# A change to a kernel

A Trainium2 kernel in raw Bass. Each change is traced through the code before it is run; then its result is given, and at the end why.

## The inputs

From the reference program:

~~~python
kernel_name = 'mk_flamingo_gated_d2_seqx_r4_0f6c3f'
~~~

The reference program's inputs, by name, type and shape:

~~~text
x: float32 [4, 1024, 256]
ctx_1024: float32 [4, 77, 256]
g_xattn: float32 [2]
g_ffn: float32 [2]
L0_xattn_wq: float32 [256, 256]
L0_xattn_bq: float32 [256]
L0_xattn_wk: float32 [256, 256]
L0_xattn_bk: float32 [256]
L0_xattn_wv: float32 [256, 256]
L0_xattn_bv: float32 [256]
L0_xattn_wo: float32 [256, 256]
L0_xattn_bo: float32 [256]
L0_ffn_w1_w: float32 [1024, 256]
L0_ffn_w1_s: float32 [1024]
L0_ffn_w2_w: float32 [1024, 256]
L0_ffn_w2_s: float32 [1024]
L0_ffn_h1_w: float32 [1024, 1024]
L0_ffn_h1_s: float32 [1024]
L0_ffn_h2_w: float32 [1024, 1024]
L0_ffn_h2_s: float32 [1024]
L0_ffn_w3_w: float32 [256, 1024]
L0_ffn_w3_s: float32 [256]
L1_xattn_ln_scale: float32 [256]
L1_xattn_ln_bias: float32 [256]
L1_xattn_Wq: float32 [256, 512]
L1_xattn_Wkv: float32 [256, 1024]
L1_xattn_Wo: float32 [512, 256]
L1_ffn_Wq: float32 [256, 512]
L1_ffn_Wkv: float32 [256, 1024]
L1_ffn_Ws: float32 [256, 8]
L1_ffn_Wo: float32 [8, 64, 256]
L1_ffn_bo: float32 [8, 256]
~~~

## The kernel

This version passes the check below. Parts that the changes do not touch are left out, as marked.

~~~python
from contextlib import ExitStack, contextmanager
import concourse.bass as bass
from concourse import mybir
F32 = mybir.dt.float32
F32R = mybir.dt.float32r
I32 = mybir.dt.int32
ALU = mybir.AluOpType
ACT = mybir.ActivationFunctionType
AX = mybir.AxisListType
P = 128
D = 256
DC = D // P
TOK = 128
PAIR = 2 * TOK
# ... lines 15 to 19 left out
    def sem(name):
        made.append(nc.alloc_semaphore(name=f"{tag}_{name}"))
        return made[-1]
# ... lines 23 to 27 left out
        self.eng, self.sem, self.n = eng, sem, 0
# ... lines 29 to 45 left out
def split_passes(hi_lo_a, hi_lo_b):
    (ah, al), (bh, bl) = hi_lo_a, hi_lo_b
    return ((ah, bh), (ah, bl), (al, bh))
# ... lines 49 to 58 left out
def cross_attention(nc, ident, gate, x_src, x_dst, ctxT, wqT, wkT, wvT, woT, bias, ln2, H, tag):
    B, _, S = ctxT.shape
    HD = wqT.shape[1]
    dh = HD // H
    C = HD // P
    HC = H // C
    G = H // 4
    SCALE = float(dh) ** -0.5
    NP = x_src.shape[0] // PAIR
# ... lines 68 to 77 stand in the diff
        wq_raw = sb("wq_raw", [P, DC, HD])
        wq = [sb("wq_hi", [P, DC, HD], F32R), sb("wq_lo", [P, DC, HD], F32R)]
        wo_raw = sb("wo_raw", [P, C, D])
        wo = [sb("wo_hi", [P, C, D], F32R), sb("wo_lo", [P, C, D], F32R)]
        wk = sb("wk", [P, DC, HD])
        wv = sb("wv", [P, DC, HD])
        cx = sb("cx", [P, DC, S])
# ... lines 85 to 87 left out
        kbias = sb("kbias", [P, C])
        vbias = sb("vbias", [S, HD])
        obias = sb("obias", [P, D])
        ln_sb = sb("ln_sb", [P, 2, DC])
        kt = sb("kt", [P, C, S])
        kt_part = [sb("kt_hi", [P, C, S], F32R), sb("kt_lo", [P, C, S], F32R)]
        kblk = [sb("kblk_hi", [P, C, HC, S], F32R), sb("kblk_lo", [P, C, HC, S], F32R)]
# ... lines 95 to 100 stand in the diff
        xn = sb("xn", [P, 2, 2, D])
        xt = sb("xt", [P, DC, PAIR])
        xt_part = [sb("xt_hi", [P, DC, PAIR], F32R), sb("xt_lo", [P, DC, PAIR], F32R)]
        qt = sb("qt", [P, C, PAIR])
        q_part = [sb("q_hi", [P, 2, C, PAIR], F32R), sb("q_lo", [P, 2, C, PAIR], F32R)]
        prob = sb("prob", [P, 2, H, S])
        negmax = sb("negmax", [P, H])
        rsum = sb("rsum", [P, 2, 2, H])
        rwide = sb("rwide", [P, 2, HD])
        pt = [sb("pt_hi", [P, 2, H, PAIR], F32R), sb("pt_lo", [P, 2, H, PAIR], F32R)]
# ... lines 111 to 116 left out
        ps_o = ctx.enter_context(nc.psum_tensor(f"{tag}_ps_o", [P, C, PAIR], F32))
        ps_m = ctx.enter_context(nc.psum_tensor(f"{tag}_ps_m", [P, 512 * max(1, C // 2)], F32))
        def diag(v):
            step = P + dh
            return [v[0:S, c * HC * P:c * HC * P + HC * step].rearrange("s (j w) -> s j w", w=step)[:, :, 0:dh]
                    for c in range(C)]
        s_w = [sem(f"w{i}") for i in range(6)]
# ... lines 124 to 133 stand in the diff
        qt_raw, q_hi, q_lo = sem("qt_raw"), sem("s_q_hi"), sem("s_q_lo")
        kt_raw, kt_hi, kt_lo, kb_hi, kb_lo = (sem(n) for n in ("s_kt", "s_kt_hi", "s_kt_lo", "s_kb_hi", "s_kb_lo"))
        vt_raw, v_hi, v_lo = sem("s_vt"), sem("s_v_hi"), sem("s_v_lo")
        d_sub, a_exp, d_r = sem("sub"), sem("exp"), sem("r")
        t_hi, t_lo = sem("t_hi"), sem("t_lo")
        r_wide, rt_copied = sem("r_wide"), sem("rt_copied")
        o_raw, o_hi, o_lo, d_fin = sem("o_raw"), sem("s_o_hi"), sem("s_o_lo"), sem("fin")
        own_v, own_a, own_p = sem("own_v"), sem("own_a"), sem("own_p")
        def batches(eng, body, own=None):
# ... lines 143 to 151 left out
        def _(sp):
            def load_x(n, at):
                sp.dma_start(x[:, at % RING, :, :], xs[n]).then_inc(x_in[at % RING], 16)
            def load_ctx(b):
                sp.dma_start(cx[:, :, :], ctxT[b].rearrange("(c p) s -> p c s", p=P)).then_inc(s_ctx, 16)
# ... lines 157 to 161 left out
            if bias:
                bq, bk, bv, bo = bias
                small += [(qbias[:, :], bq),
                          (kbias[:, :], bk),
                          (vbias[:, :], spread(bv.rearrange("(a n) -> a n", a=1), 0, S)),
                          (obias[:, :], spread(bo.rearrange("(a n) -> a n", a=1), 0, P))]
            if ln2:
# ... lines 169 to 204 stand in the diff
                pe.wait_ge(s_ctx, 16 * b + 16)
                for c in range(C):
                    for k in range(DC):
                        mm = pe.matmul(ps_m[:, c * S:(c + 1) * S], wk[:, k, c * P:(c + 1) * P], cx[:, k, :],
                                       start=k == 0, stop=k == DC - 1)
                mm.then_inc(e_k, 1)
            def v_proj():
                for k in range(DC):
                    mm = pe.matmul(ps_m[0:S, 0:HD], cx[:, k, :], wv[:, k, :], start=k == 0, stop=k == DC - 1)
                mm.then_inc(e_v, 1)
            def x_transpose(n, par):
                pe.wait_ge(ln_done, n + 1)
                for c in range(DC):
                    for t in range(2):
                        at = c * PAIR + t * TOK
                        mm = pe.transpose(ps_m[:, at:at + TOK], xn[:, par, t, c * P:(c + 1) * P], ident[:, :])
                mm.then_inc(e_xt, 1)
            def q_proj(n):
# ... lines 223 to 232 left out
            def scores(n, t, T):
                par = (t // 2) % 2
                cols = slice((t % 2) * TOK, (t % 2) * TOK + TOK)
                for g in range(G):
                    per = min(HC, 4)
                    for j in range(4 // per):
                        h = 4 * g + j * per
                        c = h // HC
                        for i, (a, kk) in enumerate(split_passes(q_part, kblk)):
                            mm = pe.matmul(ps_s[:, g, j * per * S:(j + 1) * per * S], a[:, par, c, cols],
# ... lines 243 to 251 stand in the diff
                    for j in range(4):
# ... lines 253 to 269 stand in the diff
                    for t in range(2):
                        at = c * PAIR + t * TOK
                        mm = pe.transpose(ps_m[:, at:at + TOK], rwide[:, t, c * P:(c + 1) * P], ident[:, :])
                mm.then_inc(e_rt, 1)
            def out_proj(n):
# ... lines 275 to 283 left out
                mm.then_inc(e_o, 1)
            pe.wait_ge(s_w[0], 16)
            k_proj(0, 0)
            pe.wait_ge(kt_raw, 1)
            pe.wait_ge(s_w[1], 16)
            v_proj()
            pe.wait_ge(vt_raw, 1)
            x_transpose(0, 0)
            pe.wait_ge(xt_raw, 1)
            pe.wait_ge(w_hi, 2)
            pe.wait_ge(w_lo, 2)
            q_proj(0)
# ... lines 296 to 353 stand in the diff
        def _(act):
            own = Own(act, own_a)
            def x_parts(n):
                act.wait_ge(e_xt, n + 1)
                if not (isinstance(n, int) and n == 0):
# ... lines 359 to 366 left out
                ins.then_inc(xt_raw, 1)
                act.wait_ge(xt_raw, n + 1)
# ... lines 369 to 371 left out
            def q_parts(n, par):
# ... lines 373 to 381 left out
                ins.then_inc(qt_raw, 1)
                act.wait_ge(qt_raw, n + 1)
                act.activation(q_part[0][:, par, :, :], qt[:, :, :], ACT.Copy).then_inc(q_hi, 1)
            def k_parts(b):
# ... lines 386 to 395 left out
                ins.then_inc(kt_raw, 1)
                act.wait_ge(kt_raw, b + 1)
                act.activation(kt_part[0][:, :, :], kt[:, :, :], ACT.Copy).then_inc(kt_hi, 1)
            def v_parts(b, n):
                act.wait_ge(vt_raw, b + 1)
                if n is not None:
                    act.wait_ge(e_pv, n)
# ... lines 403 to 410 stand in the diff
                                   ACT.Copy).then_inc(t_hi, 1)
            def exp(T, t):
                act.wait_ge(d_sub, T + 1)
# ... lines 414 to 423 stand in the diff
            if bias:
                own.step(act.activation(qbias[:, :], qbias[:, :], ACT.Copy, scale=SCALE))
            k_parts(0)
            act.wait_ge(s_zeros, 2)
            v_parts(0, None)
            for i, (hi, raw) in enumerate(((wq, wq_raw), (wo, wo_raw))):
                act.wait_ge(s_w[2 + i], 16)
                act.activation(hi[0][:, :, :], raw[:, :, :], ACT.Copy).then_inc(w_hi, 1)
            x_parts(0)
            q_parts(0, 0)
            def body(b, first):
# ... lines 435 to 467 stand in the diff
            own = Own(pool, own_p)
            own.link(pool.memset(one[:, :], 1.0))
            own.step(pool.memset(head_mask[:, :], 1.0))
            own.step(pool.affine_select(out=head_mask[:, :], in_=head_mask[:, :], compare_op=ALU.is_ge, fill=0.0,
# ... lines 472 to 498 stand in the diff
                                   ALU.subtract).then_inc(xt_lo, 1)
            def q_low(n, par):
                pool.wait_ge(q_hi, n + 1)
                pool.tensor_tensor(q_part[1][:, par, :, :], qt[:, :, :], q_part[0][:, par, :, :],
# ... lines 503 to 508 stand in the diff
                pool.wait_ge(d_r, 2 * n + t + 1)
                if not (isinstance(n, int) and n == 0):
                    pool.wait_ge(e_rt, n)
# ... lines 512 to 521 stand in the diff
                for c in range(C):
                    ins = pool.tensor_tensor(kblk[1][:, c, :, :], spread(kt_part[1][:, c, :].unsqueeze(1), 1, HC),
                                             spread(head_mask[:, :].unsqueeze(2), 2, S), ALU.mult)
                ins.then_inc(kb_lo, 1)
            def v_low(b):
                pool.wait_ge(v_hi, b + 1)
                for c, (hi, lo) in enumerate(zip(diag(vpad[0]), diag(vpad[1]))):
                    ins = pool.tensor_tensor(lo, vt[:, c * P:(c + 1) * P].rearrange("s (j w) -> s j w", w=dh),
# ... lines 530 to 567 stand in the diff
            own = Own(dve, own_v)
            def ln_stats(src, par, done):
                for t in range(2):
                    own.link(dve.bn_stats(stats[:, t, :], src[:, t, :]))
                own.wait()
                for t in range(2):
                    own.link(dve.bn_aggr(mv[:, par, t, :], stats[:, t, :]))
                own.wait()
                rsqrt_guess(own, dve, mv[:, par, :, 1], rs[:, par, 0, :], rs[:, par, 1, :], rs[:, par, 2, :])
                dve.tensor_scalar(rs[:, par, 2, :].bitcast(I32), rs[:, par, 2, :].bitcast(I32), -1, RSQRT_MAGIC,
                                  ALU.mult, ALU.add).then_inc(done, 1)
            def stats_1(n, par, at, times):
                dve.wait_ge(x_in[at], 16 * times)
                if not (isinstance(n, int) and n < 2):
                    dve.wait_ge(ln_done, n - 1)
                ln_stats(x[:, at, :, :], par, stat1)
            def stats_2(n, par):
# ... lines 585 to 590 stand in the diff
                    dve.wait_ge(v_lo, b)
                if bias:
                    dve.tensor_tensor(vt[:, :], ps_m[0:S, 0:HD], vbias[:, :], ALU.add).then_inc(vt_raw, 1)
                else:
                    dve.tensor_copy(vt[:, :], ps_m[0:S, 0:HD]).then_inc(vt_raw, 1)
# ... lines 596 to 603 left out
            sc = ps_s[:, :, 0:4 * S].rearrange("p g (h s) -> p g h s", h=4)
            def shift(T, t):
                dve.wait_ge(e_s, T + 1)
                own.step(dve.tensor_reduce(negmax[:, :].rearrange("p (g h) -> p g h", h=4), sc, AX.X, ALU.max,
                                           negate=True))
                if not (isinstance(T, int) and T < 2):
                    dve.wait_ge(e_t, G * (T - 1))
# ... lines 611 to 618 stand in the diff
                                      ps_t[0:S, g % 2, :].rearrange("s (h q) -> s h q", h=4),
                                      pt[0][0:S, par, 4 * g:4 * g + 4, cols], ALU.subtract).then_inc(t_lo, 1)
            def recip_sum(T, par, t):
# ... lines 622 to 624 left out
            def normalize(n):
                dve.wait_ge(e_pv, n + 1)
                dve.wait_ge(rt_copied, n + 1)
# ... lines 628 to 640 stand in the diff
            own.wait()
            dve.sem_inc(s_zeros, 1)
            stats_1(0, 0, 0, 1)
            for part in pt:
# ... lines 645 to 691 stand in the diff
        self.K = {"w1": w1T.shape[0] // P, "w2": w2T.shape[0] // P, "h1": h1T.shape[0] // P,
                  "h2": h2T.shape[0] // P, "w3": w3T.shape[0] // P}
        self.src = []
        self.at = {}
        col = 0
        for name, w in (("w1", w1T), ("w2", w2T), ("h1", h1T), ("h2", h2T), ("w3", w3T)):
            self.at[name] = (col, w.shape[1])
# ... lines 699 to 704 left out
    def chunk(self, w, name, k, a, b):
        at, width = self.at[name]
        return w[:, at + k * width + a:at + k * width + b]
def feed_forward(nc, ident, gate, x_src, x_dst, fw, w, scales, s3, exact, tag):
    BT = 4
    BLK = BT * TOK
    NB = x_src.shape[0] // BLK
    HC = fw.K["h1"]
    XR = 2
    xs = x_src.rearrange("(n t p) d -> n p t d", t=BT, p=P)
    xd = x_dst.rearrange("(n t p) d -> n p t d", t=BT, p=P)
    ADT = F32R if exact else F32
    PARTS = 2 if exact else 1
    U = 2 * HC
    with semaphores(nc, tag) as sem, ExitStack() as ctx:
        def sb(name, shape, dt=F32):
            return ctx.enter_context(nc.sbuf_tensor(f"{tag}_{name}", shape, dt))
        x = sb("x", [P, XR, BT, D])
        stats = sb("stats", [P, BT, 6])
        mv = sb("mv", [P, BT, 2])
        rs = sb("rs", [P, 4, BT])
        xn = sb("xn", [P, BT, D])
# ... lines 727 to 729 left out
        raw = sb("raw", [P, 2, BLK]) if exact else None
# ... lines 731 to 736 left out
        x_in = [sem(f"x_in{i}") for i in range(XR)]
        x_out = [sem(f"x_out{i}") for i in range(XR)]
        stat, ln, e_xt, xt_raw, xt_hi, xt_lo = (sem(n) for n in ("stat", "ln", "pe_xt", "xt_raw", "s_xt_hi", "s_xt_lo"))
# ... lines 740 to 745 left out
        def blocks(eng, body, own=None, end=NB // XR):
# ... lines 747 to 756 left out
        def _(sp):
            def load(b, at):
                sp.dma_start(x[:, at, :, :], xs[b]).then_inc(x_in[at], 16)
            def body(b, u, i, first, ahead=None):
                if not first:
                    sp.wait_ge(x_out[1 - u], 16 * (i + u))
                load(b + 1 if ahead is None else ahead, 1 - u)
                sp.wait_ge(d_y, 2 * b + 2)
                sp.dma_start(xd[b], x[:, u, :, :]).then_inc(x_out[u], 16)
# ... lines 766 to 770 left out
            for u in range(XR):
                sp.wait_ge(x_out[u], 16 * (NB // XR))
        @block.tensor
        def _(pe):
            def x_transpose(b):
# ... lines 776 to 779 left out
                mm.then_inc(e_xt, 1)
# ... lines 781 to 792 left out
            def body(b, u_, i_, first):
                for j in range(HC):
                    if j == 0:
                        pe.wait_ge(xt_hi if exact else xt_raw, b + 1)
# ... lines 797 to 803 left out
                for u in range(U):
# ... lines 805 to 808 left out
                    if u < HC:
                        ready = (lambda k: ((a_hi if exact else a_raw, HC * b + k + 1), (a_lo, HC * b + k + 1)))
                        product(ps[:, u % 4, :], "h1", u, ha, ready if u == 0 else None).then_inc(e_u, 1)
                    else:
                        ready = (lambda k: ((u_hi if exact else u_raw, U * b + k + 1), (u_lo, U * b + k + 1)))
                        product(ps[:, u % 4, :], "h2", u - HC, hb, ready if u == HC else None).then_inc(e_u, 1)
                pe.wait_ge(xt_raw, b + 1)
# ... lines 816 to 831 left out
        def _(act):
            own = Own(act, own_a)
            def x_out_of_psum(b):
                act.wait_ge(e_xt, b + 1)
                if exact:
                    if not (isinstance(b, int) and b == 0):
                        act.wait_ge(xt_lo, b)
                    act.activation(xt[:, :, :], ps_x[:, :, :], ACT.Copy).then_inc(xt_raw, 1)
                    act.wait_ge(xt_raw, b + 1)
                    act.activation(xt_part[0][:, :, :], xt[:, :, :], ACT.Copy).then_inc(xt_hi, 1)
                else:
                    act.activation(xt_part[0][:, :, :], ps_x[:, :, :], ACT.Copy).then_inc(xt_raw, 1)
            def a_high(b, j):
                if exact:
                    act.wait_ge(a_raw, HC * b + j + 1)
                    act.activation(ha[0][:, j, :], raw[:, j % 2, :], ACT.Copy).then_inc(a_hi, 1)
            x_out_of_psum(0)
            def body(b, u_, i_, first):
# ... lines 850 to 858 left out
                for u in range(U):
# ... lines 860 to 869 left out
                    act.activation(raw[:, u % 2, :], ps[:, u % 4, :], ACT.Gelu, scale=scale).then_inc(u_raw, 1)
                    act.wait_ge(u_raw, U * b + u + 1)
                    act.activation(dst, raw[:, u % 2, :], ACT.Copy).then_inc(u_hi, 1)
# ... lines 873 to 875 left out
        def _(pool):
            own = Own(pool, own_p)
            def layer_norm(b, at):
                pool.wait_ge(stat, b + 1)
                if not (isinstance(b, int) and b == 0):
                    pool.wait_ge(e_xt, b)
# ... lines 882 to 893 left out
            def body(b, u, i, first):
                layer_norm(b + 1, 1 - u)
                x_low(b + 1)
# ... lines 897 to 950 left out
def self_attention(nc, ident, gate, x_src, x_dst, wq_src, wk_src, wv_src, ws_src, wo_src, bo_src, B, H, topk):
    N = x_src.shape[0] // B
    NT = N // TOK
    KC = N // P
    HD = wq_src.shape[1]
# ... lines 956 to 980 left out
        assert slot not in AT
# ... lines 982 to 990 left out
    with semaphores(nc, "E") as sem, ExitStack() as ctx:
        def sb(name, shape, dt=F32):
            return ctx.enter_context(nc.sbuf_tensor(f"E_{name}", shape, dt))
        xp = sb("xp", [P, 2, 2, D])
        stats = sb("stats", [P, 2, 6])
        mv = sb("mv", [P, 2, 2, 2])
        rs = sb("rs", [P, 2, 4, 2])
        xn = sb("xn", [P, 2, 2, D])
# ... lines 999 to 1012 left out
        pt = [sb("pt_hi", [P, 2, KC, PAIR], F32R), sb("pt_lo", [P, 2, KC, PAIR], F32R)]
# ... lines 1014 to 1024 left out
        before, equal = (wwide[:, :, :, :].rearrange("p n t w -> p (n t w)")[:, i * NT * H * H:(i + 1) * NT * H * H]
                         .rearrange("p (t i j) -> p t i j", i=H, j=H) for i in range(2))
# ... lines 1027 to 1033 left out
        ps_o = ctx.enter_context(nc.psum_tensor("E_ps_o", [P, 2, PAIR], F32))
# ... lines 1035 to 1039 left out
        stat, ln = sem("stat"), sem("ln")
        c_hi, c_lo = sem("convert_hi"), sem("convert_lo")
        e_s, e_t, e_pv, e_m = sem("pe_s"), sem("pe_t"), sem("pe_pv"), sem("pe_item")
        m_act, m_dve = sem("item_act"), sem("item_dve")
        d_max, a_exp, t_hi, t_lo = sem("max"), sem("exp"), sem("t_hi"), sem("t_lo")
# ... lines 1045 to 1051 left out
        def batches(eng, body, own=None, waits=True):
# ... lines 1053 to 1107 left out
        def _(pe):
# ... lines 1109 to 1156 left out
            def x_transpose(q, done):
                pe.wait_ge(ln, done)
                for k in range(DC):
                    for t in range(2):
                        at = k * PAIR + t * TOK
# ... lines 1162 to 1170 left out
            def k_proj(n):
                for i, (k, (w, a)) in enumerate((k, x) for k in range(DC) for x in split_passes(wk, xt_part)):
                    mm = pe.matmul(ps_m[:, :], w[:, k, :], a[:, k, n * 512:(n + 1) * 512], start=i == 0,
                                   stop=i == 3 * DC - 1)
                return mm
            def q_proj(j, n):
                for i, (k, (w, a)) in enumerate((k, x) for k in range(DC) for x in split_passes(wq, xt_part)):
                    mm = pe.matmul(ps_m[:, :], w[:, k, j, :], a[:, k, n * 512:(n + 1) * 512], start=i == 0,
                                   stop=i == 3 * DC - 1)
                return mm
            def v_proj(n):
                for t in range(4):
                    cols = slice((4 * n + t) * TOK, (4 * n + t + 1) * TOK)
                    for i, (k, (a, w)) in enumerate((k, x) for k in range(DC) for x in split_passes(xt_part, wv)):
                        mm = pe.matmul(ps_m[:, t * P:(t + 1) * P], a[:, k, cols], w[:, k, :], start=i == 0,
                                       stop=i == 3 * DC - 1)
                return mm
# ... lines 1188 to 1194 left out
            def p_transpose(v, b):
                for g in range(2):
                    if v:
                        pe.wait_ge(t_lo, 2 * SLOTS * b + 2 * (v - 1) + g + 1)
                    for i in range(4):
                        at = (4 * g + i) * P
                        mm = pe.transpose(ps_t[:, g, i, :], prob[:, v % 2, at:at + P], ident[:, :])
                    mm.then_inc(e_t, 1)
# ... lines 1203 to 1310 left out
            def exp(v, b):
                act.wait_ge(d_max, SLOTS * b + v + 1)
                if v >= 2:
                    act.wait_ge(e_t, 2 * SLOTS * b + 2 * (v - 1))
                act.activation(prob[:, v % 2, :], ps_s[:, v % 2, :], ACT.Exp, bias=negmax[:, v % 4:v % 4 + 1],
                               scale=1.0, accum_out=den[:, head(v), v % NT:v % NT + 1]).then_inc(a_exp, 1)
            def prob_hi(v, b):
                u = v // 2
                if u >= 2 and v % 2 == 0:
                    act.wait_ge(e_pv, UNITS * b + u - 1)
                for g in range(2):
                    act.wait_ge(e_t, 2 * SLOTS * b + 2 * v + g + 1)
                    act.activation(pt[0][:, u % 2, 4 * g:4 * g + 4, (v % 2) * TOK:(v % 2 + 1) * TOK],
                                   ps_t[:, g, :, :], ACT.Copy).then_inc(t_hi, 1)
# ... lines 1325 to 1333 left out
            def out_hi(c, n, b):
                act.wait_ge(m_dve, DVE_M * b + count(READS_DVE, r_item(c, n) + 1))
                act.activation(o_part[0][:, c, n * 512:(n + 1) * 512], ot[:, n, :], ACT.Copy).then_inc(o_hi, 1)
# ... lines 1337 to 1388 left out
            def layer_norm(q, n, wait_xn):
                pool.wait_ge(stat, n + 1)
                wait_xn()
                newton(own, pool, rs[:, q % 2, 1, :], rs[:, q % 2, 2, :], rs[:, q % 2, 3, :])
                for t in range(2):
                    ins = pool.tensor_scalar(xn[:, q % 2, t, :], xp[:, q % 2, t, :], mv[:, q % 2, t, 0:1],
                                             rs[:, q % 2, 2, t:t + 1], ALU.subtract, ALU.mult)
                ins.then_inc(ln, 1)
# ... lines 1397 to 1401 left out
            def widen(c, n, b):
                pool.wait_ge(d_wgt, CP * b + c + 1)
                if c:
                    pool.wait_ge(e_m, M * b + r_item(c - 1, n) + 1)
                pool.tensor_tensor(wwide[:, n, :, :].rearrange("p t (j w) -> p t j w", j=2),
                                   spread(wgt[:, :, 4 * n:4 * n + 4].rearrange("p j t -> p t j").unsqueeze(3), 3, dh),
                                   one[:, :].unsqueeze(2).unsqueeze(3).broadcast_to([P, 4, 2, dh]),
                                   ALU.mult).then_inc(p_wide, 1)
# ... lines 1410 to 1481 left out
            def prob_lo(v, b):
                u = v // 2
                for g in range(2):
                    dve.wait_ge(t_hi, 2 * SLOTS * b + 2 * v + g + 1)
                    at = (slice(None), u % 2, slice(4 * g, 4 * g + 4), slice((v % 2) * TOK, (v % 2 + 1) * TOK))
                    dve.tensor_tensor(pt[1][at], ps_t[:, g, :, :], pt[0][at], ALU.subtract).then_inc(t_lo, 1)
# ... lines 1488 to 1555 left out
    RING = 4
# ... lines 1557 to 1605 left out
    with semaphores(nc, "G") as sem, nc.Block() as block:
# ... lines 1607 to 1630 left out
    with semaphores(nc, "S") as sem, nc.Block() as block:
# ... lines 1632 to 1649 left out
def gated_layers(nc, t, only=None):
    T = t["x"].shape[0]
# ... lines 1652 to 1674 left out
        for layer, src, dst in zip(layers, (t["x"], x1, x2, x3), (x1, x2, x3, t["out"])):
# ... lines 1676 to 1692 left out
        elif name in ("L0_xattn_bq", "L0_xattn_bk", "L1_xattn_ln_scale", "L1_xattn_ln_bias", "L0_ffn_w1_s",
                      "L0_ffn_w2_s", "L0_ffn_h1_s", "L0_ffn_h2_s"):
# ... lines 1695 to 1709 left out
~~~

## The check

Each version is built for the chip and then run in the instruction-level simulator with its race detector on. The run must end, and the outputs must be finite and agree with the reference within bounds. A version can fail by a data race, a semaphore race, a deadlock, NaN or inf, wrong values, a read of memory that it has not written, or a refusal by the build. The simulator fills memory that was never written with NaN and refuses most reads of bytes that still belong to an earlier tile. The race detector takes semaphore waits and drains, with what follows from them, as order. Queue order serves between TensorE's matmuls and transposes, except in the row-tile case below; on another engine it does not order a compute instruction's write after an earlier compute instruction's read, whatever the distance. It also counts as data races, when nothing orders them, two engines on one PSUM bank and 32-partition quadrant, reads included; two matmuls from different row tiles of one tiling mode into one bank and quadrant; and two Pool instructions in which different Q7 cores both read or both write the same 16 partitions, the cores being counted from each operand's start partition. A wait on an engine's compute instruction covers its earlier compute instructions. Most reads of SBUF or PSUM bytes last written under another tensor's name are refused, padding included.

## Change 1, to the kernel above

~~~diff
--- before.py
+++ after.py
@@ -68,10 +68,11 @@
     PB = NP // B
     TB = 2 * PB
     RING = 4
+    AHEAD = 3 if ln2 else 2
     QW = C * PAIR
     xs = x_src.rearrange("(n t p) d -> n p t d", t=2, p=P)
     xd = x_dst.rearrange("(n t p) d -> n p t d", t=2, p=P)
-    assert PB == RING and 4 * S <= 512
+    assert PB == RING and 4 * S <= 512 and H % 8 == 0
     with semaphores(nc, tag) as sem, ExitStack() as ctx:
         def sb(name, shape, dt=F32):
             return ctx.enter_context(nc.sbuf_tensor(f"{tag}_{name}", shape, dt))
@@ -95,6 +96,7 @@
         vt = sb("vt", [S, HD])
         vpad = [sb("vpad_hi", [P, H * P + P], F32R), sb("vpad_lo", [P, H * P + P], F32R)]
         x = sb("x", [P, RING, 2, D])
+        res = sb("res", [P, RING, 2, D])
         stats = sb("stats", [P, 2, 6])
         mv = sb("mv", [P, 2, 2, 2])
         rs = sb("rs", [P, 2, 4, 2])
@@ -124,10 +126,12 @@
         s_small = sem("small")
         s_ctx = sem("ctx")
         x_in = [sem(f"x_in{i}") for i in range(RING)]
+        r_in = [sem(f"r_in{i}") for i in range(RING)]
         x_out = [sem(f"x_out{i}") for i in range(RING)]
         s_const, s_zeros = sem("head_mask_made"), sem("vpad_zeroed")
         w_hi, w_lo, s_qb = sem("w_hi"), sem("w_lo"), sem("qb")
-        stat1, stat2, ln1, ln_done = sem("stat1"), sem("stat2"), sem("ln1"), sem("ln_done")
+        stat1, stat2, rs1, rs2, ln1, ln2_done = (sem(n) for n in ("stat1", "stat2", "rs1", "rs2", "ln1", "ln2_done"))
+        ln_done = ln2_done if ln2 else ln1
         e_xt, e_q, e_s, e_t, e_pv, e_rt, e_o, e_k, e_v = (sem(n) for n in (
             "pe_xt", "pe_q", "pe_s", "pe_t", "pe_pv", "pe_rt", "pe_o", "pe_k", "pe_v"))
         xt_raw, xt_hi, xt_lo = sem("xt_raw"), sem("s_xt_hi"), sem("s_xt_lo")
@@ -169,36 +173,35 @@
                 small += [(ln_sb[:, i, :], v) for i, v in enumerate(ln2)]
             for dst, src in small:
                 sp.dma_start(dst, src).then_inc(s_small, 16)
-            for n in range(1, RING - 1):
+            for n in range(1, AHEAD + 1):
                 load_x(n, n)
-            def body(b, first):
+            def store(n, p):
+                sp.wait_ge(d_fin, n + 1)
+                sp.dma_start(xd[n], res[:, p % RING, :, :]).then_inc(x_out[p % RING], 16)
+            def body(b, first, last=False):
                 for p in range(PB):
                     n = PB * b + p
-                    if p == 0:
+                    if p == 1:
                         sp.wait_ge(e_v, b + 1)
-                        if first or B > 1:
-                            load_ctx_next(b, first)
-                    if not (first and p == 0):
-                        sp.wait_ge(d_fin, n)
-                        sp.dma_start(xd[n - 1], x[:, (p - 1) % RING, :, :]).then_inc(x_out[(p - 1) % RING], 16)
-                        sp.wait_ge(x_out[(p - 1) % RING], 16 * (b + (1 if p else 0)))
-                    load_next(n, p)
-            def load_ctx_next(b, first):
-                sp.dma_start(cx[:, :, :], ctxT[b + 1].rearrange("(c p) s -> p c s", p=P)).then_inc(s_ctx, 16)
-            def load_next(n, p):
-                load_x(n + RING - 1, p - 1)
+                        load_ctx(0 if last else b + 1)
+                    if not first:
+                        sp.wait_ge(x_out[p], 16 * b)
+                    sp.dma_start(res[:, p, :, :], xs[n]).then_inc(r_in[p], 16)
+                    m = p + AHEAD + 1
+                    if not (first and m < RING):
+                        sp.wait_ge(ln1, n + AHEAD - 2)
+                    load_x(m - PB if last and m >= PB else n + AHEAD + 1, m)
+                    if not (first and p < 2):
+                        store(n - 2, p - 2)
             body(0, True)
             with sp.Fori(1, B - 1) as b:
                 body(b, False)
-            def load_ctx_next(b, first):
-                load_ctx(0)
-            def load_next(n, p):
-                load_x(n + RING - 1 if p == 0 else p - 1, p - 1)
-            body(B - 1, False)
-            sp.wait_ge(d_fin, NP)
-            sp.dma_start(xd[NP - 1], x[:, RING - 1, :, :]).then_inc(x_out[RING - 1], 16)
+            body(B - 1, False, True)
+            for n in (NP - 2, NP - 1):
+                store(n, n)
             for i in range(RING):
                 sp.wait_ge(x_out[i], 16 * B)
+                sp.wait_ge(x_in[i], 16 * len(range(i, NP + AHEAD + 1, RING)))
         @block.tensor
         def _(pe):
             def k_proj(b, t):
@@ -243,9 +246,9 @@
                                            kk[:, c, h % HC:h % HC + per, :],
                                            start=i == 0, stop=i == 2)
                 mm.then_inc(e_s, 1)
-            def p_transpose(T, t):
+            def p_transpose(T, t, half):
                 pe.wait_ge(a_exp, T + 1)
-                for g in range(G):
+                for g in range(G // 2 * half, G // 2 * (half + 1)):
                     u = G * T + g
                     if not (isinstance(u, int) and u < 2):
                         pe.wait_ge(t_lo, u - 1)
@@ -253,17 +256,18 @@
                         mm = pe.transpose(ps_t[0:S, g % 2, j * TOK:(j + 1) * TOK],
                                           prob[:, t % 2, 4 * g + j, :], ident[:, :])
                     mm.then_inc(e_t, 1)
-            def pv(n, par):
-                pe.wait_ge(t_lo, G * (2 * n + 2))
-                for c in range(C):
-                    i = 0
-                    for j in range(HC):
-                        h = c * HC + j
-                        for v, a in split_passes(vpad, pt):
-                            mm = pe.matmul(ps_o[:, c, :], v[:, h * P:(h + 1) * P], a[:, par, h, :],
-                                           start=i == 0, stop=i == 3 * HC - 1)
-                            i += 1
-                mm.then_inc(e_pv, 1)
+            def pv(n, par, part):
+                if part == 0:
+                    pe.wait_ge(t_lo, G * (2 * n + 1) + G // 2)
+                elif part == 2:
+                    pe.wait_ge(t_lo, G * (2 * n + 2))
+                for h in range(H // 4 * part, H // 4 * (part + 1)):
+                    c, j = divmod(h, HC)
+                    for i, (v, a) in enumerate(split_passes(vpad, pt)):
+                        mm = pe.matmul(ps_o[:, c, :], v[:, h * P:(h + 1) * P], a[:, par, h, :],
+                                       start=j == 0 and i == 0, stop=j == HC - 1 and i == 2)
+                if part == 3:
+                    mm.then_inc(e_pv, 1)
             def r_transpose(n):
                 pe.wait_ge(r_wide, 2 * n + 2)
                 for c in range(C):
@@ -296,58 +300,75 @@
             def body(b, first):
                 for p in range(PB):
                     n = PB * b + p
-                    lag = not (first and p == 0)
                     T = 2 * n
+                    one_before, two_before = not first or p >= 1, not first or p >= 2
+                    if one_before:
+                        p_transpose(T - 1, 1, 0)
                     if p == 0:
                         pe.wait_ge(kb_hi, b + 1)
                         pe.wait_ge(kb_lo, b + 1)
                     pe.wait_ge(q_hi, n + 1)
                     pe.wait_ge(q_lo, n + 1)
-                    if lag:
+                    if one_before:
                         pe.wait_ge(d_sub, T)
                     scores(n, 2 * p, T)
-                    if not lag:
-                        pe.wait_ge(qt_raw, 1)
-                    elif not (first and p == 1):
-                        pe.wait_ge(d_fin, n - 1)
+                    if p == 1 and not first:
+                        pe.wait_ge(vt_raw, b + 1)
+                    elif two_before:
+                        pe.wait_ge(rt_copied, n - 1)
+                    else:
+                        pe.wait_ge(qt_raw, n + 1)
                     x_transpose(n + 1, (p + 1) % 2)
-                    if lag:
-                        p_transpose(T - 1, 1)
-                        if not (first and p == 1):
+                    if one_before:
+                        if two_before:
                             pe.wait_ge(o_raw, n - 1)
                         if p == 1:
                             pe.wait_ge(v_hi, b + 1)
                             pe.wait_ge(v_lo, b + 1)
-                        pv(n - 1, (p - 1) % 2)
+                        pv(n - 1, (p - 1) % 2, 0)
+                        p_transpose(T - 1, 1, 1)
+                    if p == PB - 1:
                         pe.wait_ge(xt_raw, n + 2)
-                        r_transpose(n - 1)
-                        if p == 0:
-                            pe.wait_ge(rt_copied, n)
-                            v_proj()
+                        k_proj(b + 1, n)
+                    if one_before:
+                        pv(n - 1, (p - 1) % 2, 1)
+                    if two_before:
+                        if p == PB - 1:
+                            pe.wait_ge(kt_raw, b + 2)
+                        else:
+                            pe.wait_ge(xt_raw, n + 2)
+                        out_proj(n - 2)
+                    p_transpose(T, 0, 0)
                     pe.wait_ge(d_sub, T + 1)
                     scores(n, 2 * p + 1, T + 1)
-                    if not lag:
+                    if two_before:
+                        pe.wait_ge(d_fin, n - 1)
+                    else:
                         pe.wait_ge(xt_raw, n + 2)
-                    elif p == 0:
-                        pe.wait_ge(vt_raw, b + 1)
-                    else:
+                    q_proj(n + 1)
+                    if one_before:
+                        pv(n - 1, (p - 1) % 2, 2)
+                    p_transpose(T, 0, 1)
+                    if one_before:
+                        pe.wait_ge(qt_raw, n + 2)
+                        r_transpose(n - 1)
+                        pv(n - 1, (p - 1) % 2, 3)
+                    if p == 0 and not first:
                         pe.wait_ge(rt_copied, n)
-                    if p == PB - 1:
-                        k_proj(b + 1, n)
-                        pe.wait_ge(kt_raw, b + 2)
-                    q_proj(n + 1)
-                    p_transpose(T, 0)
-                    if lag:
-                        pe.wait_ge(qt_raw, n + 2)
-                        out_proj(n - 1)
+                        v_proj()
             batches(pe, body)
             n = NP
-            pe.wait_ge(qt_raw, n + 1)
-            p_transpose(2 * n - 1, 1)
+            p_transpose(2 * n - 1, 1, 0)
             pe.wait_ge(o_raw, n - 1)
-            pv(n - 1, (n - 1) % 2)
+            pv(n - 1, (n - 1) % 2, 0)
+            p_transpose(2 * n - 1, 1, 1)
+            pv(n - 1, (n - 1) % 2, 1)
+            pe.wait_ge(rt_copied, n - 1)
+            out_proj(n - 2)
+            pv(n - 1, (n - 1) % 2, 2)
             pe.wait_ge(d_fin, n - 1)
             r_transpose(n - 1)
+            pv(n - 1, (n - 1) % 2, 3)
             pe.wait_ge(rt_copied, n)
             out_proj(n - 1)
         @block.scalar
@@ -403,8 +424,8 @@
                 for c, dst in enumerate(diag(vpad[0])):
                     ins = act.activation(dst, vt[:, c * P:(c + 1) * P].rearrange("s (j w) -> s j w", w=dh), ACT.Copy)
                 ins.then_inc(v_hi, 1)
-            def prob_hi(T, par, t):
-                for g in range(G):
+            def prob_hi(T, par, t, half):
+                for g in range(G // 2 * half, G // 2 * (half + 1)):
                     act.wait_ge(e_t, G * T + g + 1)
                     dst = pt[0][0:S, par, 4 * g:4 * g + 4, t * TOK:(t + 1) * TOK]
                     act.activation(dst, ps_t[0:S, g % 2, :].rearrange("s (h q) -> s h q", h=4),
@@ -414,10 +435,14 @@
                 act.activation(prob[:, t, :, :], prob[:, t, :, :], ACT.Exp).then_inc(a_exp, 1)
             def rt_copy(n):
                 act.wait_ge(e_rt, n + 1)
+                if not (isinstance(n, int) and n == 0):
+                    act.wait_ge(o_raw, n)
                 act.activation(rt[:, :, :], ps_m[:, 0:QW].rearrange("p (c q) -> p c q", c=C),
                                ACT.Copy).then_inc(rt_copied, 1)
             def out_hi(n):
                 act.wait_ge(o_raw, n + 1)
+                if not (isinstance(n, int) and n == 0):
+                    act.wait_ge(e_o, n)
                 act.activation(o_part[0][:, :, :], ot[:, :, :], ACT.Copy).then_inc(o_hi, 1)
             if small_n := 16 * ((4 if bias else 0) + (2 if ln2 else 0)):
                 act.wait_ge(s_small, small_n)
@@ -435,33 +460,36 @@
                 for p in range(PB):
                     n = PB * b + p
                     T = 2 * n
-                    lag = not (first and p == 0)
+                    one_before, two_before = not first or p >= 1, not first or p >= 2
+                    if one_before:
+                        if not first or p >= 3:
+                            act.wait_ge(e_pv, n - 2)
+                        prob_hi(T - 1, (p - 1) % 2, 1, 0)
+                    if two_before:
+                        out_hi(n - 2)
                     x_parts(n + 1)
-                    if lag:
-                        if not (first and p == 1):
-                            act.wait_ge(e_pv, n - 1)
-                        prob_hi(T - 1, (p - 1) % 2, 1)
-                    exp(T, 0)
-                    if lag:
-                        rt_copy(n - 1)
-                        if p == 0:
-                            v_parts(b, n)
-                        if not (first and p == 1):
-                            act.wait_ge(e_o, n - 1)
-                        out_hi(n - 1)
+                    if one_before:
+                        prob_hi(T - 1, (p - 1) % 2, 1, 1)
                     if p == PB - 1:
                         k_parts(b + 1)
+                    exp(T, 0)
+                    if two_before:
+                        act.wait_ge(e_pv, n - 1)
+                    prob_hi(T, p % 2, 0, 0)
                     q_parts(n + 1, (p + 1) % 2)
-                    if not (first and p <= 1):
-                        act.wait_ge(e_pv, n - 1)
-                    prob_hi(T, p % 2, 0)
+                    prob_hi(T, p % 2, 0, 1)
+                    if one_before:
+                        rt_copy(n - 1)
                     exp(T + 1, 1)
+                    if p == 0 and not first:
+                        v_parts(b, n)
             own.clear()
             batches(act, body, own)
             n = NP
-            prob_hi(2 * n - 1, (n - 1) % 2, 1)
+            prob_hi(2 * n - 1, (n - 1) % 2, 1, 0)
+            out_hi(n - 2)
+            prob_hi(2 * n - 1, (n - 1) % 2, 1, 1)
             rt_copy(n - 1)
-            act.wait_ge(e_o, n - 1)
             out_hi(n - 1)
         @block.gpsimd
         def _(pool):
@@ -472,27 +500,10 @@
                                         base=0, pattern=[[-dh, HC]], channel_multiplier=1))
             pool.affine_select(out=head_mask[:, :], in_=head_mask[:, :], compare_op=ALU.is_ge, fill=0.0,
                                base=dh - 1, pattern=[[dh, HC]], channel_multiplier=-1).then_inc(s_const, 1)
-            def normed(n, par, at, final):
-                if final and not ln2 and not (isinstance(n, int) and n < 2):
-                    pool.wait_ge(e_xt, n - 1)
+            def root(n, par, stat, done):
+                pool.wait_ge(stat, n + 1)
                 newton(own, pool, rs[:, par, 1, :], rs[:, par, 2, :], rs[:, par, 3, :])
-                for t in range(2):
-                    src = xn[:, par, t, :] if final and ln2 else x[:, at, t, :]
-                    ins = pool.tensor_scalar(xn[:, par, t, :], src, mv[:, par, t, 0:1],
-                                             rs[:, par, 2, t:t + 1], ALU.subtract, ALU.mult)
-                ins.then_inc(ln_done if final else ln1, 1)
-            def layer_norm_1(n, par, at):
-                pool.wait_ge(stat1, n + 1)
-                if ln2 and not (isinstance(n, int) and n < 2):
-                    pool.wait_ge(e_xt, n - 1)
-                normed(n, par, at, not ln2)
-            def layer_norm_2(n, par, at):
-                if ln2:
-                    pool.wait_ge(stat2, n + 1)
-                    normed(n, par, at, True)
-            def low(part, raw, ready, n, done):
-                pool.wait_ge(ready, n + 1)
-                pool.tensor_tensor(part[1], raw, part[0], ALU.subtract).then_inc(done, 1)
+                pool.sem_inc(done, 1)
             def x_low(n):
                 pool.wait_ge(xt_hi, n + 1)
                 pool.tensor_tensor(xt_part[1][:, :, :], xt[:, :, :], xt_part[0][:, :, :],
@@ -503,6 +514,8 @@
                                    ALU.subtract).then_inc(q_lo, 1)
             def o_low(n):
                 pool.wait_ge(o_hi, n + 1)
+                if not (isinstance(n, int) and n == 0):
+                    pool.wait_ge(e_o, n)
                 pool.tensor_tensor(o_part[1][:, :, :], ot[:, :, :], o_part[0][:, :, :],
                                    ALU.subtract).then_inc(o_lo, 1)
             def widen(n, par, t):
@@ -512,10 +525,13 @@
                 pool.tensor_tensor(rwide[:, t, :].rearrange("p (h w) -> p h w", w=dh),
                                    spread(rsum[:, par, t, :].unsqueeze(2), 2, dh),
                                    one[:, :].unsqueeze(2).broadcast_to([P, H, dh]), ALU.mult).then_inc(r_wide, 1)
-            def k_low(b, T):
+            def k_low(b):
                 pool.wait_ge(kt_hi, b + 1)
+                if not (isinstance(b, int) and b == 0):
+                    pool.wait_ge(kb_lo, b)
                 pool.tensor_tensor(kt_part[1][:, :, :], kt[:, :, :], kt_part[0][:, :, :],
                                    ALU.subtract).then_inc(kt_lo, 1)
+            def k_block_low(b, T):
                 pool.wait_ge(kt_lo, b + 1)
                 if T is not None:
                     pool.wait_ge(e_s, T)
@@ -530,38 +546,43 @@
                                              hi, ALU.subtract)
                 ins.then_inc(v_lo, 1)
             pool.wait_ge(s_const, 1)
-            layer_norm_1(0, 0, 0)
-            k_low(0, None)
-            pool.wait_ge(s_zeros, 1)
+            root(0, 0, stat1, rs1)
+            k_low(0)
+            k_block_low(0, None)
             v_low(0)
-            layer_norm_2(0, 0, 0)
+            if ln2:
+                root(0, 0, stat2, rs2)
             x_low(0)
-            layer_norm_1(1, 1, 1)
+            root(1, 1, stat1, rs1)
+            if ln2:
+                root(1, 1, stat2, rs2)
             q_low(0, 0)
-            layer_norm_2(1, 1, 1)
+            if ln2:
+                root(2, 0, stat1, rs1)
             def body(b, first):
                 for p in range(PB):
                     n = PB * b + p
-                    lag = not (first and p == 0)
+                    one_before, two_before = not first or p >= 1, not first or p >= 2
+                    if two_before:
+                        o_low(n - 2)
                     x_low(n + 1)
-                    if lag:
+                    if one_before:
                         widen(n - 1, (p - 1) % 2, 1)
-                    if lag and p == 0:
+                    root(n + AHEAD, (p + AHEAD) % 2, stat1, rs1)
+                    if p == PB - 1:
+                        k_low(b + 1)
+                    q_low(n + 1, (p + 1) % 2)
+                    if p == PB - 1:
+                        k_block_low(b + 1, 2 * n + 2)
+                    widen(n, p % 2, 0)
+                    if p == 0 and not first:
                         v_low(b)
-                    layer_norm_1(n + 2, p % 2, (p + 2) % RING)
-                    if lag:
-                        if not (first and p == 1):
-                            pool.wait_ge(e_o, n - 1)
-                        o_low(n - 1)
-                    if p == PB - 1:
-                        k_low(b + 1, 2 * n + 2)
-                    q_low(n + 1, (p + 1) % 2)
-                    widen(n, p % 2, 0)
-                    layer_norm_2(n + 2, p % 2, (p + 2) % RING)
+                    if ln2:
+                        root(n + 2, p % 2, stat2, rs2)
             own.clear()
             batches(pool, body, own)
+            o_low(NP - 2)
             widen(NP - 1, (NP - 1) % 2, 1)
-            pool.wait_ge(e_o, NP - 1)
             o_low(NP - 1)
         @block.vector
         def _(dve):
@@ -585,6 +606,20 @@
                 if ln2:
                     dve.wait_ge(ln1, n + 1)
                     ln_stats(xn[:, par, :, :], par, stat2)
+            def layer_norm(n, par, at, ready, done):
+                dve.wait_ge(ready, n + 1)
+                if at is not None and not (isinstance(n, int) and n < 2):
+                    dve.wait_ge(e_xt, n - 1)
+                for t in range(2):
+                    src = xn[:, par, t, :] if at is None else x[:, at, t, :]
+                    ins = dve.tensor_scalar(xn[:, par, t, :], src, mv[:, par, t, 0:1],
+                                            rs[:, par, 2, t:t + 1], ALU.subtract, ALU.mult)
+                ins.then_inc(done, 1)
+            def layer_norm_1(n, par, at):
+                layer_norm(n, par, at, rs1, ln1)
+            def layer_norm_2(n, par):
+                if ln2:
+                    layer_norm(n, par, None, rs2, ln2_done)
             def v_bias(b):
                 dve.wait_ge(e_v, b + 1)
                 if not (isinstance(b, int) and b == 0):
@@ -611,8 +646,8 @@
                 dve.tensor_tensor(prob[:, t, :, :].rearrange("p (g h) s -> p g h s", h=4), sc,
                                   spread(negmax[:, :].rearrange("p (g h) -> p g h", h=4).unsqueeze(3), 3, S),
                                   ALU.add).then_inc(d_sub, 1)
-            def prob_lo(T, par, t):
-                for g in range(G):
+            def prob_lo(T, par, t, half):
+                for g in range(G // 2 * half, G // 2 * (half + 1)):
                     dve.wait_ge(t_hi, G * T + g + 1)
                     cols = slice(t * TOK, (t + 1) * TOK)
                     dve.tensor_tensor(pt[1][0:S, par, 4 * g:4 * g + 4, cols],
@@ -628,13 +663,14 @@
                 if not (isinstance(n, int) and n == 0):
                     dve.wait_ge(o_lo, n)
                 dve.tensor_tensor(ot[:, :, :], ps_o[:, :, :], rt[:, :, :], ALU.mult).then_inc(o_raw, 1)
-            def residual(n, at):
+            def residual(n, at, times):
                 dve.wait_ge(e_o, n + 1)
+                dve.wait_ge(r_in[at], 16 * times)
                 src = ps_m[:, 0:2 * D].rearrange("p (t d) -> p t d", t=2)
                 if bias:
                     own.step(dve.tensor_tensor(y[:, :, :], src, spread(obias[:, :].unsqueeze(1), 1, 2), ALU.add))
                     src = y[:, :, :]
-                dve.scalar_tensor_tensor(out=x[:, at, :, :], in0=src, scalar=gate, in1=x[:, at, :, :],
+                dve.scalar_tensor_tensor(out=res[:, at, :, :], in0=src, scalar=gate, in1=res[:, at, :, :],
                                          op0=ALU.mult, op1=ALU.add).then_inc(d_fin, 1)
             own.link(dve.memset(vpad[0][:, :].bitcast(F32), 0.0))
             own.link(dve.memset(vpad[1][:, :].bitcast(F32), 0.0))
@@ -645,47 +681,64 @@
                 own.link(dve.memset(part[S // 32 * 32:P, :, :, :].bitcast(F32), 0.0))
             own.wait()
             dve.sem_inc(s_zeros, 1)
+            layer_norm_1(0, 0, 0)
             dve.wait_ge(s_const, 1)
             k_block(0, None)
             if bias:
                 dve.wait_ge(s_small, 16 * 4)
             v_bias(0)
             stats_2(0, 0)
+            stats_1(1, 1, 1, 1)
+            layer_norm_2(0, 0)
             for i, (part, raw) in enumerate(((wq, wq_raw), (wo, wo_raw))):
                 dve.wait_ge(w_hi, i + 1)
                 dve.tensor_tensor(part[1][:, :, :], raw[:, :, :], part[0][:, :, :], ALU.subtract).then_inc(w_lo, 1)
-            stats_1(1, 1, 1, 1)
+            layer_norm_1(1, 1, 1)
             stats_2(1, 1)
+            layer_norm_2(1, 1)
+            if ln2:
+                stats_1(2, 0, 2, 1)
+                layer_norm_1(2, 0, 2)
             def body(b, first):
                 for p in range(PB):
                     n = PB * b + p
                     T = 2 * n
-                    lag = not (first and p == 0)
+                    m = p + AHEAD
+                    one_before, two_before = not first or p >= 1, not first or p >= 2
+                    if two_before:
+                        normalize(n - 2)
+                    if one_before:
+                        if not first or p >= 3:
+                            dve.wait_ge(e_pv, n - 2)
+                        prob_lo(T - 1, (p - 1) % 2, 1, 0)
                     shift(T, 0)
-                    if lag:
-                        if not (first and p == 1):
-                            dve.wait_ge(e_pv, n - 1)
-                        prob_lo(T - 1, (p - 1) % 2, 1)
+                    if one_before:
+                        prob_lo(T - 1, (p - 1) % 2, 1, 1)
                     recip_sum(T, p % 2, 0)
-                    stats_1(n + 2, p % 2, (p + 2) % RING, b + (1 if p < 2 else 2))
-                    if lag:
-                        normalize(n - 1)
-                        if p == 0:
-                            v_bias(b)
+                    stats_1(n + AHEAD, m % 2, m % RING, b + 1 + m // RING)
+                    stats_2(n + 2, p % 2)
+                    if two_before:
+                        residual(n - 2, (p - 2) % RING, b + p // 2)
+                        dve.wait_ge(e_pv, n - 1)
+                    prob_lo(T, p % 2, 0, 0)
                     shift(T + 1, 1)
                     if p == PB - 1:
                         k_block(b + 1, 2 * n + 2)
-                    prob_lo(T, p % 2, 0)
+                    prob_lo(T, p % 2, 0, 1)
+                    layer_norm_1(n + AHEAD, m % 2, m % RING)
+                    layer_norm_2(n + 2, p % 2)
                     recip_sum(T + 1, p % 2, 1)
-                    stats_2(n + 2, p % 2)
-                    if lag:
-                        residual(n - 1, (p - 1) % RING)
+                    if p == 0 and not first:
+                        v_bias(b)
             own.clear()
             batches(dve, body, own)
             n = NP
-            prob_lo(2 * n - 1, (n - 1) % 2, 1)
+            normalize(n - 2)
+            prob_lo(2 * n - 1, (n - 1) % 2, 1, 0)
+            prob_lo(2 * n - 1, (n - 1) % 2, 1, 1)
+            residual(n - 2, RING - 2, B)
             normalize(n - 1)
-            residual(n - 1, RING - 1)
+            residual(n - 1, RING - 1, B)
 WCH = 1024
 class FfnWeights:
     def __init__(self, w1T, w2T, h1T, h2T, w3T):
~~~

### Trace

1. The diff, hunk by hunk.
 - Head: `AHEAD = 3 if ln2 else 2`, and an assert `H % 8 == 0`.
 - Buffers: `res` `[P, RING, 2, D]` (4·2·256·4 = 8 KiB per partition). Semaphores: `r_in[4]`, `rs1`, `rs2`, `ln2_done`; `ln_done` becomes an alias.
 - SP: `x` is prefetched `AHEAD+1` pairs ahead behind `ln1`; the residual input is reloaded into `res`; stores come from `res`; context loads at `p == 1`; new final waits.
 - PE: `p_transpose` in halves, `pv` in four parts, `out_proj` lags by two pairs; the order of users of `ps_m` changes.
 - ACT: `prob_hi` in halves; new waits in `rt_copy` and `out_hi`; `v_parts` moves to the end of `p == 0`.
 - Pool: the normalising moves away, leaving `root`; `k_low` is split; `v_low` moves; one `s_zeros` wait goes.
 - DVE: `layer_norm_1/2` are new; `residual` uses `res`; `v_bias` moves to the end of `p == 0`.

2. Ring of `x`. The body loads pair `n + AHEAD + 1` into slot `m % 4`; its last tenant is pair `n+AHEAD-3`, freed by `sp.wait_ge(ln1, n + AHEAD - 2)`. With AHEAD = 3, n = 0, slot 0 is reloaded after ln1 ≥ 1, which is `layer_norm_1(0)`. `stats_1(n+AHEAD)` wants `b + 1 + m // RING` loads: n = 0, m = 3 gives 1; n = 1, m = 4 gives 2. Both agree. Total loads are NP+AHEAD+1, matching the final `len(range(...))`.

3. `res`. Load of pair n waits `x_out[p]` at 16·b, so the store of n-4 has landed. `residual(n-2, (p-2) % RING, b + p // 2)`: p = 0 is slot 2 of batch b-1, b loads; p = 2 is slot 0 of batch b, b+1 loads. The tail uses B. In DVE, `dve.wait_ge(r_in[at], 16 * times)` precedes the read. Closed.

4. Users of `ps_m` on PE, in order: `x_transpose(n+1)`, at p = 3 `k_proj`, `out_proj(n-2)`, `q_proj(n+1)`, `r_transpose(n-1)`, at p = 0 `v_proj`. Their waits are `rt_copied n-1` (or `vt_raw b+1` at p = 1, or `qt_raw` at the start), `xt_raw n+2`, `kt_raw b+2`/`xt_raw`, `d_fin n-1`, `qt_raw n+2`, `rt_copied n`. Each names the reader of the previous content. The tail: `rt_copied n-1`, `d_fin n-1`, `rt_copied n`. No bank conflict here.

5. `pv` parts. Does part 0 read heads not yet written? `pv(n-1, …, 0)` waits `G*(2n-1) + G//2`: all of tile 2n-2 and the first G/2 groups of tile 2n-1, i.e. heads 0..H/2-1. Parts 0 and 1 use exactly these; part 2 waits `G*2n`. `start` stays on the first matmul of each c, and the groups run one after the other, so one group's clear meets only finished neighbours. `o_raw n-1` guards `ps_o`. Closed.

6. `pt`, `prob`, `rt`, `ot`. `prob_hi(T, …)` waits `e_pv n-1`, so `pv(n-2)`, the last user of that parity, is done. `shift(T+1)` waits `e_t G*T`, which PE issues before `scores(T+1)`. `rt_copy(n-1)` waits `o_raw n-1`; `out_hi(n-2)` waits `e_o n-2`. `recip_sum` rewrites `rsum` of pair n-2 after `normalize(n-2)`, whose `rt_copied` follows `r_wide`. Closed.

7. `root` ends with `pool.sem_inc(done, 1)`, which the PSUM page of the Trainium skill says is no completion signal when it is a bare sequencer increment. Does `newton` end in a wait? Its lines are left out. In `self_attention`, `newton` is followed directly by a `tensor_scalar` reading `rs[:, q % 2, 2, ...]`, which suggests it does, but no printed line decides it.

8. The removed `pool.wait_ge(s_zeros, 1)`: `v_low` waits `v_hi`, and ACT has `act.wait_ge(s_zeros, 2)` before `v_parts(0, None)`. Order survives.

9. Prologue with ln2. DVE `layer_norm_1(0)` needs rs1 ≥ 1 from the first Pool root. `layer_norm_2(0)` needs rs2 ≥ 1, after Pool's `v_low(0)`, whose chain is `v_hi` ← `vt_raw` ← `v_bias(0)`; DVE runs `v_bias(0)` before `layer_norm_2(0)`. `layer_norm_1(2, 0, 2)` needs rs1 ≥ 3, after `q_low(0, 0)`, whose `q_proj(0)` needs `w_lo` 2, issued earlier by DVE. It proceeds.

10. Same question at p = 0 of a later batch: does the order of `v_bias` and `layer_norm_2` still permit progress? Take b = 1, p = 0, n = 4 (PB = 4), ln2 on.
 - DVE's body order: `layer_norm_1(n + AHEAD, …)`, `layer_norm_2(n + 2, p % 2)`, `recip_sum(T + 1, …)`, then `if p == 0 and not first: v_bias(b)`.
 - `layer_norm_2(6, 0)` runs `dve.wait_ge(ready, n + 1)`: rs2 ≥ 7.
 - Pool's increments of rs2 so far: roots of pairs 0 and 1 in the prologue, then pairs 2, 3, 4, 5 in batch 0. That is 6. The seventh is `root(6, 0, stat2, rs2)` in this trip.
 - Pool's order in this trip: `widen(n, p % 2, 0)`, `if p == 0 and not first: v_low(b)`, then `if ln2: root(n + 2, …)`. So `v_low(1)` is in front.
 - `v_low(1)` has `pool.wait_ge(v_hi, b + 1)`: v_hi ≥ 2. Batch 0 gave 1. The second comes from ACT's `v_parts(1, 4)`.
 - `v_parts` starts with `act.wait_ge(vt_raw, b + 1)`: vt_raw ≥ 2. Only `v_bias` increments `vt_raw`, and `v_bias(1)` sits on DVE behind `layer_norm_2(6, 0)`.
 So DVE waits on Pool, Pool on ACT, ACT on DVE.

11. Could another increment break the ring? `rs2` is increased only by `root(…, rs2)`; `v_hi` only by `v_parts`; `vt_raw` only by `v_bias`. Each engine issues its stream in order, so no later instruction overtakes an unmet wait. A slow or fast schedule makes no difference.

12. Is the path taken? `layer_norm_2` acts only under `if ln2`. `gated_layers` names "L1_xattn_ln_scale" and "L1_xattn_ln_bias", and the kernel has an `ln_sb` for two vectors, so at least one cross-attention layer evidently passes ln2; the call is left out. A not-first body occurs through the Fori. Without ln2 the same trip goes through: DVE waits only rs1 from a root placed before `v_low`, then reaches `v_bias(b)`.

13. Earlier faults? The layer without ln2 closed above. Space grows 8 KiB plus nothing else, with no total possible. Semaphores grow by a few. In the ln2 layer, batch 0 skips `v_low`/`v_bias` in the body, so it runs; the ring closes at pair 4.

14. Weighing: the cycle rs2 → v_hi → vt_raw is certain on every schedule once a layer with ln2 reaches its second batch; the `newton` ending is only unseen. The forecast is a hang in the ln2 cross-attention layer at batch 1, p = 0.

Verdict before the run: it deadlocks (chance of passing: 4 in 100).

### Result

The version deadlocked.

~~~text
DeadlockException: Deadlock detected!
simulate(): machine quiescent with 13 timeline(s) still parked — deadlock:
  Core 0: ACT waits for DVE, DVE waits for PL, PL waits for ACT.
  The program has branches, so an instruction said to be still to come may never run.
  Core 0: ACT is stuck at I-11221 (EventSemaphore, just before kernel.py:425): C_s_vt (Sem151) is 1 and must be >= 2. DVE I-12661 (TensorCopy, kernel.py:630) would add 1, but comes 5 instructions after I-12653, where DVE is stuck.
  Core 0: DVE is stuck at I-12653 (TensorScalarPtr, kernel.py:615): C_rs2 (Sem128) is 6 and must be >= 7. PL I-11935 (EventSemaphore, just before kernel.py:519) woul
~~~

## Trying a fix

Step 10 of the trace found this ring: `C_rs2` 6 of 7 holds DVE, `C_s_vt` 1 of 2 holds ACT; Pool's count is cut off. A repair must issue `root(n + 2, …)` before `v_low(b)`, matching DVE's order and keeping `v_bias` late behind `v_proj`.

~~~diff
--- before.py
+++ after.py
@@ -576,8 +576,8 @@
                         k_block_low(b + 1, 2 * n + 2)
                     widen(n, p % 2, 0)
+                    if ln2:
+                        root(n + 2, p % 2, stat2, rs2)
                     if p == 0 and not first:
                         v_low(b)
-                    if ln2:
-                        root(n + 2, p % 2, stat2, rs2)
             own.clear()
             batches(pool, body, own)
~~~

The root needs only `stat2`, raised by `stats_2(n + 2)`, which DVE issues before `layer_norm_2` and `v_bias`. DVE then reaches `v_bias`, ACT `v_parts`, Pool `v_low`. No count or buffer changes, and `v_low` still precedes the next trip, as `pv` expects. A race over the unseen ending of `newton` before `sem_inc`, or a later fault the hang hid, remains possible but less likely. Chance of passing: 84 in 100.

The patched version passed the check.

The run confirms that this order ends with correct values and no race (simulator only, not on a chip). The patch cures the fault: on Pool, `v_low(b)` at `p == 0` now follows the second root, and nothing else of the change is lost. "A repair must issue" is too strong. By the printed lines, moving `v_bias(b)` to just ahead of `layer_norm_2` on DVE would also break the ring, since `v_proj` and what stands in front of it on PE wait for nothing that DVE issues after that place (not run, and the inner lines of `q_proj` are left out).

## Why change 1 failed

The rule comes from in-order queues: an engine parked on a semaphore issues nothing behind that wait, so the awaited increment may not depend on one of its own later instructions.

Before the change Pool did the normalising inside its `layer_norm_2`, so DVE never waited for the second root of the same trip, and it ran `v_bias(b)` straight after `normalize(n - 1)`. Moving the `tensor_scalar` to DVE, with `v_bias(b)` behind it, closed the ring.

A chip would hang too: the engines run their own instruction streams and meet only through semaphores, so these waits can never be met (not run).

The trace in hindsight. The forecast was right, and steps 10 and 11 decided it. Step 12 inferred from the names `L1_xattn_ln_scale` and `L1_xattn_ln_bias` that a layer passes `ln2`, since the call is left out; the stuck wait on `C_rs2` settles that. Step 7 left open whether `newton`, whose lines are left out, ends in a wait. The failing run does not settle it, but the patched version keeps the same `root` and its race check is clean.

To carry over. When work moves from one engine to another and leaves a new semaphore wait behind, follow that wait through every in-order queue it touches, in a later batch as well as the first, and check that the increment does not stand behind something that the waiting engine issues later.
